# A change to a kernel

A Trainium2 kernel in raw Bass. Each change is traced through the code before it is run; then its result is given, and at the end why.

## The inputs

The reference program's inputs, by name, type and shape:

~~~text
x: float32 [16, 1024, 512]
ctx_1024: float32 [16, 64, 512]
fside_Bx16_0: float32 [16, 16]
L0_xattn_ln1_w: float32 [512]
L0_xattn_ln1_b: float32 [512]
L0_xattn_ln2_w: float32 [512]
L0_xattn_ln2_b: float32 [512]
L0_xattn_Wq: float32 [512, 1024]
L0_xattn_Wkv: float32 [512, 2048]
L0_xattn_Wout: float32 [1024, 512]
L0_ffn_weight: float32 [512, 512]
L0_ffn_aux_weight1: float32 [512, 512]
L0_ffn_aux_weight2: float32 [512, 512]
L0_ffn_bias: float32 [512]
~~~

## The kernel

This version passes the check below. Parts that the changes do not touch are left out, as marked.

~~~python
from contextlib import ExitStack
import numpy as np
import concourse.bass as bass
from concourse import mybir
F32 = mybir.dt.float32
F32R = mybir.dt.float32r
ALU = mybir.AluOpType
ACT = mybir.ActivationFunctionType
AX_XY = mybir.AxisListType.XY
P = 128
BANK = 512
EPS = 1e-5
B, ROWS, D = 16, 1024, 512
CTX, H, DH = 64, 16, 64
INNER = H * DH
PAIRS = H // 2
DC = D // P
TPB = ROWS // P
T = B * TPB
RING = 8
SCALE = DH ** -0.5
assert DH == CTX == P // 2 and D == BANK and INNER == 2 * BANK and TPB == 8 == RING
def build(nc, x, x_turned, ctx_rows, fs_cols, ln1_w, ln1_b, ln2_w, ln2_b, wqT, wkv, wout, ffn_wT, aux1T, aux2,
          ffn_bias, ident_in, out):
    p_scratch = nc.dram_tensor("p_scratch", (2, P, INNER), F32, kind="Internal").ap()
    bias_scratch = nc.dram_tensor("bias_scratch", (B, INNER), F32, kind="Internal").ap()
    x2_scratch = nc.dram_tensor("x2_scratch", (2, P, D), F32, kind="Internal").ap()
    m_scratch = nc.dram_tensor("m_scratch", (B, DC, 2, P, BANK), F32, kind="Internal").ap()
    wst_scratch = nc.dram_tensor("wst_scratch", (PAIRS * DC, P, 2, P), F32, kind="Internal").ap()
    kv_scratch = nc.dram_tensor("kv_scratch", (2, PAIRS, P, B, CTX), F32, kind="Internal").ap()
    x_t = x.rearrange("b (n p) d -> (b n) p d", p=P)
    xT_t = x_turned
    out_t = out.rearrange("b (n p) d -> (b n) p d", p=P)
    with ExitStack() as ctx:
        def sb(name, cols, dt=F32):
            return ctx.enter_context(nc.sbuf_tensor(name, [P, cols], dt))
        def sem(name):
            return ctx.enter_context(nc.semaphore(name))
# ... lines 39 to 43 left out
        W3_hi, W3_lo = sb("W3_hi", DC * D, F32R), sb("W3_lo", DC * D, F32R)
        bdv = sb("bdv", PAIRS * 2 * P, F32R)
        wst = [sb(f"wst{i}", 2 * P, F32R) for i in range(2)]
        evac = sb("evac", BANK)
        xT_hi, xT_lo = sb("xT_hi", D, F32R), sb("xT_lo", D, F32R)
        x2T_hi, x2T_lo = sb("x2T_hi", D, F32R), sb("x2T_lo", D, F32R)
        with nc.sbuf_tensor("stage_more", [P, 4 * D], F32) as stage_more:
            pass
        pT_hi, pT_lo = sb("pT_hi", INNER, F32R), sb("pT_lo", INNER, F32R)
        with nc.sbuf_tensor("bdk", [P, 8 * D], F32R) as bdk:
# ... lines 54 to 56 left out
        p_moved, x2_moved, turned = sb("p_moved", INNER), sb("x2_moved", D), sb("turned", D)
        ffn_bias_row = sb("ffn_bias_row", D)
        minus_half = sb("minus_half", 1)
        st1, st2 = sb("st1", 3), sb("st2", 3)
        eps1, eps2 = sb("eps1", 1), sb("eps2", 1)
        var1, var2 = sb("var1", 1), sb("var2", 1)
        rs1, rs2 = sb("rs1", 1), sb("rs2", 1)
# ... lines 64 to 67 left out
        def carve():
            at = [0]
            def take(cols):
                at[0] += cols
                assert at[0] <= 16 * D
                return area[:, at[0] - cols:at[0]]
            return take
# ... lines 75 to 86 left out
        xr = [take(D) for _ in range(4)]
        S = [take(INNER) for _ in range(2)]
        xT, hid = take(D), take(D)
        bias = take(INNER)
        xr = xr + [take(D) for _ in range(RING - 4)]
        banks = [ctx.enter_context(nc.psum_tensor(f"bank{i}", [P, BANK], F32)) for i in range(8)]
        S_ps = banks[0:2]
        tile_ps, junk_ps, O_ps, F_ps = banks[4:8]
# ... lines 95 to 97 left out
        def at_least(eng, s, n):
            if not isinstance(n, int) or n > 0:
                eng.wait_ge(s, n)
        def passes(eng, ps, pairs, wait_lo=None, last=True):
            n = 0
            for sh, _, mh, ml in pairs:
                for mv in (mh, ml):
                    mm = eng.matmul(ps, sh, mv, start=(n == 0), stop=False)
                    n += 1
            if wait_lo:
                wait_lo()
            for k, (_, sl, mh, _) in enumerate(pairs):
                mm = eng.matmul(ps, sl, mh, start=False, stop=(k == len(pairs) - 1))
            return mm
        RING_W = 5
# ... lines 113 to 117 left out
        WQ, WO = pairs_of(wqT), pairs_of(wout)
# ... lines 119 to 123 left out
        WK_FIRST = len(chunks)
        chunks += [(wk_v[0, k], M0_hi, M0_lo, k * 1024, "w3") for k in range(4)]
        WQ_FIRST = len(chunks)
        chunks += [(WQ[g], M1_hi, M1_lo, g * 1024, "w3") for g in range(4)]
        chunks += [(WO[g], Wo_hi, Wo_lo, g * 1024, "k") for g in range(4)]
        CHUNKS = len(chunks)
        turn_bank, prod_ps = banks[0:4], banks[4:8]
        CTX_TILES = B * CTX // P
# ... lines 132 to 155 left out
        s_const, s_ones, s_ident, s_ln1, s_rows = (sem(n) for n in ("s_const", "s_ones", "s_ident", "s_ln1", "s_rows"))
        s_stage = [sem(f"s_stage{i}") for i in range(RING_W)]
        s_ctx = [sem(f"s_ctx{i}") for i in range(3)]
        CENTERED = {c: n for n, c in enumerate((4, 5, *range(WQ_FIRST, WQ_FIRST + 4)))}
# ... lines 160 to 169 left out
        def evacuated(step, i):
            if step == "turn":
                cut = lambda y: y.rearrange("p (k r) -> p k r", k=DC)
                return [cut(y[:, :])[:, :, i * P:(i + 1) * P] for y in (N_hi, N_lo)] + [cut(turn_bank[i % 4][:])]
            hi, lo, col = (M1_hi, M1_lo, 2048) if step == "a12" else (W3_hi, W3_lo, 0)
            return [y[:, col + i * D:col + (i + 1) * D] for y in (hi, lo)] + [prod_ps[i][:]]
# ... lines 176 to 178 left out
            def load_chunk(c):
                at_least(sp, s_slo, c - RING_W + 1)
                dst, src = stage[c % RING_W], chunks[c][0]
                if len(src.shape) == 3:
                    dst = dst.rearrange("p (k n) -> p k n", k=2)
                sp.dma_start(dst, src).then_inc(s_stage[c % RING_W], 16)
            def load_row(row, dst, s):
                sp.dma_start(dst, row.rearrange("(a n) -> a n", a=1).to_broadcast([P, D])).then_inc(s, 16)
            def load_ctx(i):
                sp.dma_start(ctx_in[i % 3], ctx_t[i]).then_inc(s_ctx[i % 3], 16)
            def store_bias(k):
                half, p = k // 8, k % 8
                sp.wait_ge(s_kbo, k + 1)
                for h in range(2):
                    rows = bias_scratch[half * 8:half * 8 + 8].rearrange(
                        "b (q h s k j) -> q k h b s j", q=2, h=2, s=2, k=4)[p // 4, p % 4, h:h + 1]
                    sp.dma_start(rows, bias_out[k % 2][h * DH:h * DH + 1, :].rearrange("o (b s j) -> o b s j", b=8, s=2)).then_inc(s_kbst[k % 2], 16)
# ... lines 196 to 291 left out
        def bias_evacuate(act, k):
            act.wait_ge(s_kb, k + 1)
            at_least(act, s_kbst[k % 2], 32 * (k // 2))
            act.copy(bias_out[k % 2], kb_ps[k % 2][:]).then_inc(s_kbo, 1)
# ... lines 296 to 328 left out
        def setup_dve(dve):
# ... lines 330 to 334 left out
            for step, i in steps:
# ... lines 336 to 393 left out
                if step == "kv" and i >= 16:
# ... lines 395 to 404 left out
                    at_least(dve, s_kul, k - 1)
                    dve.tensor_tensor(by_batch(ku[k % 2]), by_batch(prod_ps[i % 4][:]), of_head(U_fac), ALU.mult).then_inc(s_ku, 1)
                    dve.wait_ge(s_kvst[i % 2], 16 * (i // 2))
                    dve.tensor_tensor(by_batch(kv_out[i % 2]), by_batch(prod_ps[i % 4][:]), of_head(F_fac),
                                      ALU.mult).then_inc(s_kvo, 1)
                if step == "k0":
                    dve.wait_ge(s_k0h, i + 1)
                    dve.tensor_tensor(k0_diag(1, i), k0_dense(i), k0_diag(0, i).bitcast(F32), ALU.subtract).then_inc(s_k0l, 1)
        def bias_sums(pe, k):
            pe.wait_ge(s_ones, 3)
            pe.wait_ge(s_kul, k + 1)
            at_least(pe, s_kbo, k - 1)
            pe.matmul(kb_ps[k % 2][:], head_ones, ku_hi[k % 2][:], start=True, stop=False)
            pe.matmul(kb_ps[k % 2][:], head_ones, ku_lo[k % 2][:], start=False, stop=True).then_inc(s_kb, 1)
        def setup_pe(pe):
            for step, i in pe_steps:
                if step == "mix":
                    ks = (2 * i, 2 * i + 1)
                    st = lambda y, k: y[:, k * D + m * P:k * D + (m + 1) * P]
                    mo = lambda y, k: y[:, k * D:(k + 1) * D]
                    pe.wait_ge(s_shi, 2 * i + 2)
                    for m in range(4):
                        for k in ks:
                            pe.matmul(prod_ps[m][:], st(M0_hi, k), mo(M1_hi, k), start=(k == 0), stop=False)
                    pe.wait_ge(s_slo, 2 * i + 2)
                    for m in range(4):
                        for k in ks:
                            pe.matmul(prod_ps[m][:], st(M0_hi, k), mo(M1_lo, k), start=False, stop=False)
                            mm = pe.matmul(prod_ps[m][:], st(M0_lo, k), mo(M1_hi, k), start=False, stop=(k == 3))
                        if i == 1:
                            mm.then_inc(s_a12[0], 1)
                if step == "w3":
                    if i == 0:
                        pe.wait_ge(s_slo, 6)
                        pe.wait_ge(s_a12[2], 4)
                    st = lambda y, k: y[:, 2048 + k * D + i * P:2048 + k * D + (i + 1) * P]
                    mo = lambda y, k: y[:, 2048 + k * D:2048 + (k + 1) * D]
                    passes(pe, prod_ps[i][:], [(st(M0_hi, k), st(M0_lo, k), mo(M1_hi, k), mo(M1_lo, k))
                                               for k in range(DC)]).then_inc(s_w3[0], 1)
                if step == "turn":
                    if i == 0:
                        pe.wait_ge(s_ident, 16)
                    at_least(pe, s_turn[2], i - 3)
                    pe.wait_ge(s_czb, i + 1)
                    for k in range(DC):
                        tr = pe.transpose(turn_bank[i % 4][:, k * P:(k + 1) * P], ctx_in[i % 3][:, k * P:(k + 1) * P], ident)
                    tr.then_inc(s_turn[0], 1)
                if step == "kv":
                    which, half, p = kv_where(i)
                    if i == 0:
                        pe.wait_ge(s_slo, WK_FIRST)
                    if i == 16:
                        pe.wait_ge(s_slo, WQ_FIRST)
                    if i in (0, 8):
                        pe.wait_ge(s_turn[2], 4 + 4 * half)
                    if i < 4:
                        pe.wait_ge(s_w3[2], i + 1)
                    else:
                        pe.wait_ge(s_kvo, i - 3)
                    w = (Wo_hi, Wo_lo) if which else (M0_hi, M0_lo)
                    st = lambda y, k: y[:, k * INNER + p * P:k * INNER + (p + 1) * P]
                    mo = lambda y, k: y[:, k * 1024 + half * BANK:k * 1024 + (half + 1) * BANK]
                    passes(pe, prod_ps[i % 4][:], [(st(w[0], k), st(w[1], k), mo(N_hi, k), mo(N_lo, k))
                                                   for k in range(DC)]).then_inc(s_kv, 1)
                if step == "kb":
                    bias_sums(pe, i)
        two = lambda name: [sem(f"{name}{i}") for i in range(2)]
        s_xin = [sem(f"s_xin{i}") for i in range(RING)]
        s_xout = [sem(f"s_xout{i}") for i in range(RING)]
        s_kin, s_vin = sem("s_kin"), sem("s_vin")
        s_xsum1, s_mean1, s_sq1, s_var1, s_rs1 = (sem(n) for n in ("s_xsum1", "s_mean1", "s_sq1", "s_var1", "s_rs1"))
        s_xsum2, s_mean2, s_sq2, s_var2, s_rs2 = (sem(n) for n in ("s_xsum2", "s_mean2", "s_sq2", "s_var2", "s_rs2"))
        s_x2w, s_x2r, s_x2t = sem("s_x2w"), sem("s_x2r"), sem("s_x2t")
        s_xT = sem("s_xT")
        s_xTh, s_xTl = sem("s_xTh"), sem("s_xTl")
        s_x2Th, s_x2Tl = sem("s_x2Th"), sem("s_x2Tl")
        s_sc, s_sb, s_mx, s_sub, s_ex = two("s_sc"), two("s_sb"), two("s_mx"), two("s_sub"), two("s_ex")
        s_sum, s_inv, s_p = two("s_sum"), two("s_inv"), two("s_p")
        s_pw, s_pr = two("s_pw"), sem("s_pr")
        s_pt, s_pTh, s_pTl = two("s_pt"), two("s_pTh"), two("s_pTl")
        s_o, s_x2, s_f, s_fb, s_th, s_y = (sem(n) for n in ("s_o", "s_x2", "s_f", "s_fb", "s_th", "s_y"))
        s_m, s_mh, s_ml = (sem(n) for n in ("s_m", "s_mh", "s_ml"))
        s_m1r = two("s_m1r")
        s_m1w = sem("s_m1w")
        s_k0in, s_kz, s_k0h, s_k0l, s_wstw = (sem(n) for n in ("s_k0in", "s_kz", "s_k0h", "s_k0l", "s_wstw"))
        s_wst, s_tw_half = two("s_wst"), two("s_tw_half")
        s_mt, s_tev, s_tw = sem("s_mt"), sem("s_tev"), sem("s_tw")
        s_land, s_lh, s_ll = sem("s_land"), sem("s_lh"), sem("s_ll")
        s_n, s_nh, s_nl = sem("s_n"), sem("s_nh"), sem("s_nl")
        s_bin = sem("s_bin")
        s_kh, s_kl = sem("s_kh"), sem("s_kl")
        s_vh, s_vp = sem("s_vh"), sem("s_vp")
        J2 = CTX // 2
        heads = lambda a: a.rearrange("p (h s k j) -> p h k s j", h=2, s=2, j=J2)
        half_of = lambda a, q: a[:, q * BANK:(q + 1) * BANK]
        H2 = H // 2
        def diag(bd, part, half):
            blocks = bd[half * DH:(half + 1) * DH, :].rearrange("p (q c) -> p q c", c=2 * P)
            return blocks[:, :, part * P + half * CTX:part * P + (half + 1) * CTX]
        def bd_cols(bd, p, part, n=1):
            return bd[:, (2 * p + part) * P:(2 * p + part + n) * P]
        def dense(y, half):
            return y[half * DH:(half + 1) * DH, :].rearrange("p (q j) -> p q j", j=CTX)
        def load_x(sp, u, r):
            at_least(sp, s_xout[r], 16 * (u // RING))
            if u in (2, 3):
                sp.wait_ge(s_m1w, 16 * 8)
            sp.dma_start(xr[r], x_t[bass.ds(u, 1), :, :].rearrange("o p d -> (o p) d")).then_inc(s_xin[r], 16)
        def load_xT(sp, u):
            at_least(sp, s_xTl, u)
            sp.dma_start(xT, xT_t[bass.ds(u, 1), :, :].rearrange("o p c -> (o p) c")).then_inc(s_xT, 16)
        def load_bias(sp, b):
            at_least(sp, s_sb[1], 8 * b)
            if b < 2:
                for w in s_kbst:
                    sp.wait_ge(w, 32 * (4 if b == 0 else 8))
            sp.dma_start(bias, bias_scratch[bass.ds(b, 1), :].to_broadcast([P, INNER])).then_inc(s_bin, 16)
        def x_loaded(eng, u, r):
            eng.wait_ge(s_xin[r], 2 * (u - r) + 16)
        def v_raw(b):
            return land if b else x2_moved
        def load_v(sp, b):
            at_least(sp, s_ll, min(8 * b + 1, T - TPB) if b else 0)
            src = kv_scratch[1].rearrange("q p b j -> b p q j")[bass.ds(b, 1)].rearrange("o p q j -> (o p) q j")
            sp.dma_start(v_raw(b)[:].rearrange("p (q j) -> p q j", j=CTX), src).then_inc(s_vin, 16)
        def diag_lo(dve, bd, s_hi, s_done, b):
            dve.wait_ge(s_hi, b + 1)
            for half in range(2):
                last = dve.tensor_tensor(diag(bd, 1, half), dense(v_raw(b), half), diag(bd, 0, half).bitcast(F32), ALU.subtract)
            last.then_inc(s_done, 1)
        def k0_diag(part, half):
            blocks = bdk[half * DH:(half + 1) * DH, part * 2048:(part + 1) * 2048].rearrange("p (n c) -> p n c", c=P)
            return blocks[:, :, half * CTX:(half + 1) * CTX]
        def k0_dense(half):
            return k0_raw[half * DH:(half + 1) * DH, :].rearrange("p (n j) -> p n j", j=CTX)
        def v_prepare_act(act, b):
            act.wait_ge(s_vin, 16 * b + 16)
            if b == 0:
                act.wait_ge(s_kb, 2 * PAIRS)
            at_least(act, s_n, 8 * b)
            for half in range(2):
                last = act.copy(diag(bdv, 0, half), dense(v_raw(b), half))
            last.then_inc(s_vh, 1)
        m_where = lambda c: ((c // 2) % 4, 2 * (c // 8) + c % 2)
        in_pairs = lambda a: a.rearrange("p (i a j) -> p i a j", i=2, j=J2)
        def m_ps(c, b):
            return m0_ps[c % 4][:].rearrange("p (i b a j) -> p i b a j", i=2, b=2, j=J2)[:, :, b]
        def m1_part(c):
            return m1_raw[c // 2][:, (c % 2) * 2 * P:(c % 2 + 1) * 2 * P]
        def m_part(y, c, dt=F32R):
            dc, g = m_where(c)
            cols = half_of(y[:, dc * INNER:(dc + 1) * INNER].bitcast(dt), g // 2)
            return cols.rearrange("p (a k j) -> p k a j", a=4, j=J2)[:, 2 * (g % 2):2 * (g % 2) + 2]
        def m_bank_read(pe, c):
            pe.wait_ge(s_ml, c + 1)
            pe.wait_ge(s_m1r[c % 2], c // 2 + 1)
        def fold_m_pe(pe):
            pe.wait_ge(s_k0l, 2)
            for c in range(16):
# ... lines 564 to 578 left out
                mm.then_inc(s_m, 1)
        def m1_read(eng, c, copy):
            copy(m1_part(c).rearrange("p (i a j) -> p i a j", i=2, j=J2), m_ps(c, 1)).then_inc(s_m1r[c % 2], 1)
        def m0_act(act):
            for c in range(16):
                act.wait_ge(s_m, c + 1)
                act.copy(m_part(M0_hi, c), m_ps(c, 0)).then_inc(s_mh, 1)
                if c % 2 == 0:
                    m1_read(act, c, act.copy)
# ... lines 588 to 596 left out
        def m0_dve(dve):
            for c in range(16):
                dve.wait_ge(s_mh, c + 1)
                if c % 2 == 0:
                    dve.wait_ge(s_m1r[0], c // 2 + 1)
                dve.tensor_tensor(m_part(M0_lo, c), m_ps(c, 0), m_part(M0_hi, c, F32), ALU.subtract).then_inc(s_ml, 1)
                if c % 2:
                    m1_read(dve, c, dve.tensor_copy)
        GROUPS = ((2, 2), (4, 4), (8, 4), (12, 4))
# ... lines 606 to 613 left out
        TILES = 4 * 32
        assert sorted(tile_at.values()) == list(range(TILES))
        def first_of_pair(t):
            return [tile_at[t, place] // 4 for place in "AC" if tile_at.get((t, place), 1) % 4 == 0]
        def load_wst(sp, n):
            if n < TILES:
                at_least(sp, s_mt, n - 1)
                sp.dma_start(wst[n % 2][:].bitcast(F32).rearrange("p (h d) -> p h d", h=2), wst_scratch[n % 32]).then_inc(s_wst[n % 2], 16)
        def load_k(sp, kp):
            if kp < TILES // 4:
                b0, nb = GROUPS[kp // 8]
                at_least(sp, s_kl, kp)
                for half in range(2):
                    sp.dma_start(k_raw[half * DH:(half + 1) * DH, 0:2 * nb * CTX].rearrange("e (h c) -> e h c", h=2),
                                 kv_scratch[0, kp % 8, :, b0:b0 + nb, :].rearrange("(h e) b j -> e h (b j)", h=2)).then_inc(s_kin, 16)
        def k_split_hi(act, kp):
            cols = slice(0, 2 * GROUPS[kp // 8][1] * CTX)
            act.wait_ge(s_kin, 32 * kp + 32)
            at_least(act, s_mt, 4 * kp)
            act.copy(k_hi[:, cols], k_raw[:, cols]).then_inc(s_kh, 1)
        def k_split_lo(eng, kp):
            cols = slice(0, 2 * GROUPS[kp // 8][1] * CTX)
            eng.wait_ge(s_kh, kp + 1)
            eng.tensor_tensor(k_lo[:, cols], k_raw[:, cols], k_hi[:, cols].bitcast(F32), ALU.subtract).then_inc(s_kl, 1)
        def tile_bufs(n):
            nb = GROUPS[n // 32][1]
            at = (n % 2) * 2 * P if nb == 2 else 0
            return nb, tile_ps[:, at:at + nb * P], evac[:, at:at + nb * P]
        def tile_pe(pe, n):
            nb, ps, _ = tile_bufs(n)
            pe.wait_ge(s_wst[n % 2], 16 * (n // 2) + 16)
            pe.wait_ge(s_kl, n // 4 + 1)
            at_least(pe, s_tev, n)
            for h in range(2):
                own = slice(h * nb * CTX, (h + 1) * nb * CTX)
                st = wst[n % 2][:, h * P:(h + 1) * P]
                pe.matmul(ps[:, own], st, k_hi[:, own], start=True, stop=False)
                mm = pe.matmul(ps[:, own], st, k_lo[:, own], start=False, stop=True)
            mm.then_inc(s_mt, 1)
        def tile_evacuate(act, n):
# ... lines 654 to 662 left out
            else:
                act.wait_ge(s_tw, 16 * (n - 32))
            act.copy(buf.rearrange("p (b h j) -> p h b j", b=nb, h=2), ps.rearrange("p (h b j) -> p h b j", h=2, b=nb)).then_inc(s_tev, 1)
        def tile_store(sp, n):
            nb, _, buf = tile_bufs(n)
            b0, p, dc = GROUPS[n // 32][0], n % 32 // 4, n % 4
            sp.wait_ge(s_tev, n + 1)
            sp.dma_start(m_scratch[b0:b0 + nb, dc, p // 4, :, (p % 4) * P:(p % 4 + 1) * P].rearrange("b d c -> d b c"),
                         buf.rearrange("p (b c) -> p b c", b=nb)).then_inc(s_tw_half[n % 2] if nb == 2 else s_tw, 16)
        def landed_in(t):
            if t < TPB:
                return t - 1 if t else None
            return t if t < T - TPB else None
        def load_land(sp, l):
            b, j = l // 8, l % 8
            at_least(sp, s_ll, l)
            if b and j == 1:
                sp.wait_ge(s_vp, b + 1)
            if j == 0:
                if b == 0:
                    sp.wait_ge(s_m1w, 16 * 8)
            if j % 4 == 0:
                stored = 16 * (j // 4 + 1)
                if b + 1 == 2:
                    for q in s_tw_half:
                        sp.wait_ge(q, 16 * stored // 2)
                if b + 1 in (4, 8, 12):
                    sp.wait_ge(s_tw, 16 * (32 * ((b + 1) // 4 - 1) + stored))
            sp.dma_start(land[:], m_scratch[b + 1, j % 4, j // 4]).then_inc(s_land, 16)
        def m_land(y, l):
            b, j = l // 8, l % 8
            return half_of(y[(b + 1) % 2][:, (j % 4) * INNER:(j % 4 + 1) * INNER], j // 4).rearrange("p (a k j) -> p a k j", a=4, k=4)
        land_raw = land[:].rearrange("p (k a j) -> p a k j", a=4, k=4)
        def land_hi(act, l):
            b = l // 8
            act.wait_ge(s_land, 16 * l + 16)
            at_least(act, s_sc[1], 8 * b)
            if l == 0:
                act.wait_ge(s_m, 16)
                act.wait_ge(s_wstw, 16 * 16)
            act.copy(m_land(M_hi, l), land_raw).then_inc(s_lh, 1)
        def land_lo(eng, l):
            eng.wait_ge(s_lh, l + 1)
            eng.tensor_tensor(m_land(M_lo, l), land_raw, m_land(M_hi, l).bitcast(F32), ALU.subtract).then_inc(s_ll, 1)
        def fold_banks(b8):
            return fold_ps if b8 else first_fold_ps
        def fold_n_pe(pe, b8, free):
            pe.wait_ge(s_vp, b8 // 8 + 1)
            use = fold_banks(b8)
            for p in range(PAIRS):
                if p < len(use):
                    free(p)
                else:
                    pe.wait_ge(s_nl, b8 + p - len(use) + 1)
                mo = lambda y: y[:, p * D:(p + 1) * D]
                passes(pe, use[p % len(use)][:], [(bd_cols(bdv, p, 0), bd_cols(bdv, p, 1), mo(Wo_hi), mo(Wo_lo))]).then_inc(s_n, 1)
        def fold_n_act(act, b8, cs):
            use = fold_banks(b8)
            for c in cs:
                act.wait_ge(s_n, b8 + c + 1)
                act.copy(n_cols(N_hi, c), use[c % len(use)][:]).then_inc(s_nh, 1)
        def fold_n_dve(dve, b8, cs):
            use = fold_banks(b8)
            for c in cs:
                dve.wait_ge(s_nh, b8 + c + 1)
                dve.tensor_tensor(n_cols(N_lo, c), use[c % len(use)][:], n_cols(N_hi, c).bitcast(F32), ALU.subtract).then_inc(s_nl, 1)
        n_cols = lambda y, c: y[:, c * D:(c + 1) * D]
        def layernorm_stats(act, src, st, var, eps, s_sum, s_mean, s_sq, s_var, s_rs, u, mul):
            act.activation(junk_ps[:], src, ACT.Identity, accum_out=st[:, 0:1]).then_inc(s_sum, 1)
            act.wait_ge(s_sum, u + 1)
            act.activation(st[:, 1:2], st[:, 0:1], ACT.Identity, scale=-1.0 / D).then_inc(s_mean, 1)
            act.wait_ge(s_mean, u + 1)
            act.activation(junk_ps[:], src, ACT.Square, bias=st[:, 1:2], accum_out=st[:, 2:3]).then_inc(s_sq, 1)
            act.wait_ge(s_sq, u + 1)
            at_least(act, s_rs, u)
            act.activation(var[:], st[:, 2:3], ACT.Identity, bias=eps[:], scale=mul / D).then_inc(s_var, 1)
        def ln1_stats(act, u, r):
            x_loaded(act, u, r)
            layernorm_stats(act, xr[r], st1, var1, eps1, s_xsum1, s_mean1, s_sq1, s_var1, s_rs1, u, 1.0 + EPS)
        def pow1(pool, u):
            pool.wait_ge(s_var1, u + 1)
            at_least(pool, s_sb[1], u)
            pool.tensor_tensor(rs1[:], var1[:], minus_half[:], ALU.pow).then_inc(s_rs1, 1)
        def xT_split_hi(act, u):
            act.wait_ge(s_xT, 16 * u + 16)
            if u == 0:
                act.wait_ge(s_kb, 2 * PAIRS)
            at_least(act, s_sc[1], u)
            act.copy(xT_hi[:], xT).then_inc(s_xTh, 1)
        def xT_split_lo(eng, u):
            eng.wait_ge(s_xTh, u + 1)
            at_least(eng, s_sc[1], u)
            eng.tensor_tensor(xT_lo[:], xT, xT_hi[:].bitcast(F32), ALU.subtract).then_inc(s_xTl, 1)
        def tile_of(u):
            return 0 <= u < T
        def slot_sp(sp, t, m):
            def store(place, u=t):
                if (u, place) in tile_at:
                    tile_store(sp, tile_at[u, place])
            def next_wst(place, u=t):
                if (u, place) in tile_at:
                    load_wst(sp, tile_at[u, place] + 2)
            def write_p(q):
                sp.wait_ge(s_p[q], t + 1)
                sp.dma_start(p_scratch[t % 2].rearrange("p (a q c) -> q p a c", a=4, q=2)[q],
                             half_of(S[t % 2], q).rearrange("p (a c) -> p a c", a=4)).then_inc(s_pw[q], 16)
# ... lines 769 to 772 left out
                load_x(sp, t + 2, (t + 2) % RING)
            if tile_of(t - 1):
                u = t - 1
                for q in range(2):
                    sp.wait_ge(s_pw[q], 16 * u + 16)
                at_least(sp, s_pt[1], u)
                for a in range(4):
                    src = p_scratch[u % 2].rearrange("(g r) (a w) -> a r g w", g=4, a=4)[a]
                    sp.dma_start(p_moved[a * J2:(a + 1) * J2, :].rearrange("p (g w) -> p g w", g=4), src).then_inc(s_pr, 16)
            if t == TPB:
                load_land(sp, t)
            store("D", t - 1)
            if tile_of(t - 3):
                u = t - 3
                sp.wait_ge(s_x2w, 16 * u + 16)
                at_least(sp, s_x2t, u)
                if u == 0:
                    sp.wait_ge(s_vp, 1)
                for a in range(4):
                    src = x2_scratch[u % 2].rearrange("(g r) (a c) -> a r g c", g=4, a=4)[a]
                    dst = x2_moved[a * J2:(a + 1) * J2, :].rearrange("p (g c) -> p g c", g=4)
                    sp.dma_start(dst, src).then_inc(s_x2r, 16)
            if tile_of(t - 5):
                u, r = t - 5, (t - 5) % RING
                sp.wait_ge(s_y, u + 1)
                sp.dma_start(out_t[bass.ds(u, 1), :, :].rearrange("o p d -> (o p) d"), xr[r]).then_inc(s_xout[r], 16)
            next_wst("A")
            for kp in first_of_pair(t):
                load_k(sp, kp + 1)
            if m == 0 and 0 < t < T:
                load_v(sp, t // TPB)
            elif 0 < t < TPB:
                load_land(sp, t)
            elif TPB <= t < T - TPB - 1:
                load_land(sp, t + 1)
            if m == TPB - 1 and t + 1 < T:
                load_bias(sp, (t + 1) // TPB)
            store("A")
            if t < T:
                write_p(0)
            next_wst("B")
            store("B")
            if t < T:
                write_p(1)
            if tile_of(t - 2):
                u = t - 2
                sp.wait_ge(s_x2, u + 1)
                sp.dma_start(x2_scratch[u % 2], xr[u % RING]).then_inc(s_x2w, 16)
            next_wst("C")
            store("C")
            if t == 0:
                load_land(sp, 0)
            elif m == 0 and t + 1 < T - TPB:
                load_land(sp, t + 1)
        def slot_pe(pe, t, m):
            M_hi_now, M_lo_now = M_hi[t // TPB % 2], M_lo[t // TPB % 2]
            st = lambda y, k: y[:, k * P:(k + 1) * P]
            def tile(place):
                if (t, place) in tile_at:
                    tile_pe(pe, tile_at[t, place])
# ... lines 833 to 835 left out
            if t < T:
                pe.wait_ge(s_xTh, t + 1)
                for q in range(2):
# ... lines 839 to 847 left out
                    passes(pe, S_ps[q][:], [(st(xT_hi, k), st(xT_lo, k), mo(M_hi_now, k), mo(M_lo_now, k)) for k in range(DC)],
                           (lambda: pe.wait_ge(s_xTl, t + 1)) if q == 0 else None).then_inc(s_sc[q], 1)
            tile("A")
            if t == 2:
                fold_n_pe(pe, 0, lambda p: pe.wait_ge(s_kvo, 4 * PAIRS))
            if tile_of(t - 2):
                u = t - 2
                at_least(pe, s_x2, u)
            for q in range(2):
                if tile_of(t - 2):
                    if m == 2:
                        pe.wait_ge(s_nl, u + 4 + 4 * q)
                    ks = range(4 * q, 4 * q + 4)
                    pe.wait_ge(s_pTh[q], u + 1)
                    for k in ks:
                        for mv in (N_hi, N_lo):
                            pe.matmul(O_ps[:], st(pT_hi, k), n_cols(mv, k), start=(k == 0 and mv is N_hi), stop=False)
                    pe.wait_ge(s_pTl[q], u + 1)
                    for k in ks:
                        mm = pe.matmul(O_ps[:], st(pT_lo, k), n_cols(N_hi, k), start=False, stop=(k == 7))
                    if q == 1:
                        mm.then_inc(s_o, 1)
                tile("BC"[q])
            if tile_of(t - 4):
                u = t - 4
                pe.wait_ge(s_x2Th, u + 1)
                at_least(pe, s_fb, u)
                mo = lambda y, k: y[:, k * D:(k + 1) * D]
                passes(pe, F_ps[:], [(st(x2T_hi, k), st(x2T_lo, k), mo(W3_hi, k), mo(W3_lo, k)) for k in range(DC)],
                       lambda: pe.wait_ge(s_x2Tl, u + 1)).then_inc(s_f, 1)
            if m == 1 and 1 < t < T:
                fold_n_pe(pe, t - 1, lambda p: pe.wait_ge(s_sb[p], t + 1) if p < 2 else None)
            tile("D")
        def slot_act(act, t, m):
            def evacuate(place, u=t):
                if (u, place) in tile_at:
                    tile_evacuate(act, tile_at[u, place])
            def exp(q):
                act.wait_ge(s_sub[q], t + 1)
                s = half_of(S[t % 2], q)
                act.activation(s, s, ACT.Exp).then_inc(s_ex[q], 1)
            def pT_hi_part(q, u):
                at_least(act, s_o, u)
                act.wait_ge(s_pt[q], u + 1)
                act.copy(half_of(pT_hi, q), turned[:]).then_inc(s_pTh[q], 1)
            if t > 1:
                for kp in first_of_pair(t):
                    k_split_hi(act, kp)
            if tile_of(t - 2):
                pT_hi_part(1, t - 2)
            if tile_of(t - 5):
                act.wait_ge(s_fb, t - 4)
                act.activation(hid, hid, ACT.Tanh).then_inc(s_th, 1)
            evacuate("D", t - 1)
            if tile_of(t - 4):
                u = t - 4
                act.wait_ge(s_x2, u + 1)
                layernorm_stats(act, xr[u % RING], st2, var2, eps2, s_xsum2, s_mean2, s_sq2, s_var2, s_rs2, u, 1.0)
                act.wait_ge(s_x2t, u + 1)
                at_least(act, s_f, u)
                act.copy(x2T_hi[:], turned[:]).then_inc(s_x2Th, 1)
            if landed_in(t) is not None:
                land_hi(act, landed_in(t))
            if t < T:
                exp(0)
            evacuate("A")
            if t == 0:
                xT_split_hi(act, 1)
            if t == 2:
                fold_n_act(act, 0, range(4))
            elif t + 1 < T:
                ln1_stats(act, t + 1, (t + 1) % RING)
            if t < T:
# ... lines 921 to 939 left out
        def slot_dve(dve, t, m):
            def read_scores(q):
                dve.wait_ge(s_sc[q], t + 1)
                if m == 0 and q == 0:
                    dve.wait_ge(s_bin, 2 * t + 16)
                if t == 0 and q == 0:
                    dve.wait_ge(s_m1w, 16 * 8)
                dve.wait_ge(s_rs1, t + 1)
                dve.scalar_tensor_tensor(out=half_of(S[t % 2], q), in0=S_ps[q][:], scalar=rs1[:, 0:1],
                                         in1=half_of(bias, q), op0=ALU.mult, op1=ALU.add).then_inc(s_sb[q], 1)
            def maximum(q):
                dve.wait_ge(s_sb[q], t + 1)
                dve.tensor_reduce(row_max[t % 2][:, q * H2:(q + 1) * H2], heads(half_of(S[t % 2], q)), AX_XY,
                                  ALU.max).then_inc(s_mx[q], 1)
            def inverse_sums(q):
                hs = slice(q * H2, (q + 1) * H2)
                dve.wait_ge(s_ex[q], t + 1)
                dve.tensor_reduce(row_sum[t % 2][:, hs], heads(half_of(S[t % 2], q)), AX_XY, ALU.add).then_inc(s_sum[q], 1)
                dve.wait_ge(s_sum[q], t + 1)
                sums = row_sum[t % 2][:, hs].rearrange("p (h k) -> p h k", h=2).unsqueeze(2).to_broadcast([P, 2, 2, 4])
                dve.reciprocal(row_inv[t % 2][:, q * H:(q + 1) * H].rearrange("p (h s k) -> p h s k", h=2, s=2),
                               sums).then_inc(s_inv[q], 1)
            def turn(blocks, done):
                dve.transpose(turned[:].rearrange("p (k g r) -> p k g r", k=4, g=4), blocks).then_inc(done, 1)
            def turn_p(q, u):
                dve.wait_ge(s_pr, 64 * u + 64)
                turn(p_moved[:].rearrange("p (g q k j) -> p q k g j", g=4, q=2, k=4)[:, q], s_pt[q])
            def pT_lo_part(q, u):
                at_least(dve, s_o, u)
                dve.wait_ge(s_pTh[q], u + 1)
                dve.tensor_tensor(half_of(pT_lo, q), turned[:], half_of(pT_hi, q).bitcast(F32),
                                  ALU.subtract).then_inc(s_pTl[q], 1)
            if tile_of(t - 2):
                dve.wait_ge(s_pTl[0], t - 1)
                turn_p(1, t - 2)
            if tile_of(t - 5):
                u = t - 5
                dve.wait_ge(s_f, u + 1)
                at_least(dve, s_y, u)
                dve.wait_ge(s_rs2, u + 1)
                dve.scalar_tensor_tensor(out=hid, in0=F_ps[:], scalar=rs2[:, 0:1], in1=ffn_bias_row[:],
                                         op0=ALU.mult, op1=ALU.add).then_inc(s_fb, 1)
            if tile_of(t - 2):
                pT_lo_part(1, t - 2)
            if tile_of(t - 4):
                u = t - 4
                dve.wait_ge(s_x2r, 64 * u + 64)
                dve.wait_ge(s_pTl[1], min(t - 1, T))
                turn(x2_moved[:].rearrange("p (g k j) -> p k g j", g=4, j=J2), s_x2t)
            if t < T:
                read_scores(0)
                maximum(0)
            if tile_of(t - 4):
                u = t - 4
                dve.wait_ge(s_x2Th, u + 1)
                at_least(dve, s_f, u)
                dve.tensor_tensor(x2T_lo[:], turned[:], x2T_hi[:].bitcast(F32), ALU.subtract).then_inc(s_x2Tl, 1)
            if t < T:
                read_scores(1)
                maximum(1)
            if t == 1:
                diag_lo(dve, bdv, s_vh, s_vp, 0)
            if t < T:
                inverse_sums(0)
            if t == 2:
                fold_n_dve(dve, 0, range(4))
            if t < T:
                inverse_sums(1)
            if t == 2:
                fold_n_dve(dve, 0, range(4, 8))
            if tile_of(t - 2):
                u = t - 2
                dve.wait_ge(s_o, u + 1)
                dve.tensor_tensor(xr[u % RING], O_ps[:], xr[u % RING], ALU.add).then_inc(s_x2, 1)
            if tile_of(t - 1):
                if t >= 4:
                    dve.wait_ge(s_x2Tl, t - 3)
                elif t >= 2:
                    dve.wait_ge(s_pTl[1], t - 1)
                turn_p(0, t - 1)
                pT_lo_part(0, t - 1)
# ... lines 1021 to 1024 left out
        def slot_pool(pool, t, m):
            def subtract_maximum(q):
                pool.wait_ge(s_mx[q], t + 1)
                for h in range(2):
                    s = half_of(S[t % 2], q)[:, h * 256:(h + 1) * 256].rearrange("p (s k j) -> p s k j", s=2, j=J2)
                    row = row_max[t % 2][:, q * H2 + 4 * h:q * H2 + 4 * h + 4].unsqueeze(1).unsqueeze(3)
                    last = pool.tensor_tensor(s, s, row.to_broadcast([P, 2, 4, J2]), ALU.subtract)
                last.then_inc(s_sub[q], 1)
            def normalise(q):
                pool.wait_ge(s_inv[q], t + 1)
                s = half_of(S[t % 2], q).rearrange("p (c j) -> p c j", j=J2)
                inv = row_inv[t % 2][:, q * H:(q + 1) * H].unsqueeze(2).to_broadcast([P, H, J2])
                pool.tensor_tensor(s, s, inv, ALU.mult).then_inc(s_p[q], 1)
            if t > 1:
                for kp in first_of_pair(t):
                    k_split_lo(pool, kp)
            if tile_of(t - 5):
                u = t - 5
                pool.wait_ge(s_th, u + 1)
                pool.tensor_tensor(xr[u % RING], xr[u % RING], hid, ALU.add).then_inc(s_y, 1)
            if t < T:
                subtract_maximum(0)
            if landed_in(t) is not None:
                land_lo(pool, landed_in(t))
            if t < T:
                subtract_maximum(1)
            if t == 0:
                xT_split_lo(pool, 1)
            if t < T:
# ... lines 1054 to 1061 left out
            if tile_of(t - 4):
                u = t - 4
                pool.wait_ge(s_var2, u + 1)
                at_least(pool, s_fb, u)
                pool.tensor_tensor(rs2[:], var2[:], minus_half[:], ALU.pow).then_inc(s_rs2, 1)
            if t == TPB - 1:
                land_lo(pool, t)
        def run(eng, slot):
            for t in range(T + 5):
                slot(eng, t, t % TPB)
        with nc.Block() as block:
            @block.sync
            def _(sp):
                setup_sp(sp)
                run(sp, slot_sp)
                for r in range(RING):
                    sp.wait_ge(s_xout[r], 16 * (T // RING))
            @block.tensor
            def _(pe):
                setup_pe(pe)
                pe.wait_ge(s_slo, CHUNKS)
                fold_m_pe(pe)
                run(pe, slot_pe)
            @block.scalar
            def _(act):
                setup_act(act)
                m0_act(act)
                run(act, slot_act)
            @block.vector
            def _(dve):
                setup_dve(dve)
                m0_dve(dve)
                xT_split_lo(dve, 0)
                run(dve, slot_dve)
            @block.gpsimd
            def _(pool):
                setup_pool(pool)
                run(pool, slot_pool)
def kernel(x, ctx_1024, fside_Bx16_0, L0_xattn_ln1_w, L0_xattn_ln1_b, L0_xattn_ln2_w, L0_xattn_ln2_b,
# ... lines 1101 to 1123 left out
    args = [nc.dram_tensor(f"{name}_dram", a.shape, mybir.dt.from_np(a.dtype), kind="ExternalInput").ap()
            for name, a in arrays.items()]
    out = nc.dram_tensor("y_dram", (B, ROWS, D), F32, kind="ExternalOutput").ap()
# ... lines 1127 to 1130 left out
~~~

## The check

Each version is built for the chip and then run in the instruction-level simulator with its race detector on. The run must end, and the outputs must be finite and agree with the reference within bounds. A version can fail by a data race, a semaphore race, a deadlock, NaN or inf, wrong values, a read of memory that it has not written, or a refusal by the build. The simulator fills memory that was never written with NaN and refuses most reads of bytes that still belong to an earlier tile.

## Change 1, to the kernel above

~~~diff
--- before.py
+++ after.py
@@ -492,6 +492,9 @@
         s_land, s_lh, s_ll = sem("s_land"), sem("s_lh"), sem("s_ll")
         s_n, s_nh, s_nl = sem("s_n"), sem("s_nh"), sem("s_nl")
         s_bin = sem("s_bin")
+        s_x2a, s_x2n = sem("s_x2a"), sem("s_x2n")
+        s_fl, s_fbl, s_thl, s_last = (sem(n) for n in ("s_fl", "s_fbl", "s_thl", "s_last"))
+        s_yl = two("s_yl")
         s_kh, s_kl = sem("s_kh"), sem("s_kl")
         s_vh, s_vp = sem("s_vh"), sem("s_vp")
         J2 = CTX // 2
@@ -753,6 +756,14 @@
             eng.wait_ge(s_xTh, u + 1)
             at_least(eng, s_sc[1], u)
             eng.tensor_tensor(xT_lo[:], xT, xT_hi[:].bitcast(F32), ALU.subtract).then_inc(s_xTl, 1)
+        LAST = T - 1
+        ident2, x2_apart, hid_last = evac[:, 0:P], p_moved[:, 0:D], xT
+        F_last = (F_ps, O_ps)
+        last_half = lambda a, h: a[:, h * (D // 2):(h + 1) * (D // 2)]
+        def x2T_of(u):
+            return (xT_hi, xT_lo) if u == LAST - 1 else (x2T_hi, x2T_lo)
+        def F_of(u):
+            return S_ps[0] if u == LAST - 1 else F_ps
         def tile_of(u):
             return 0 <= u < T
         def slot_sp(sp, t, m):
@@ -782,7 +793,10 @@
             if t == TPB:
                 load_land(sp, t)
             store("D", t - 1)
-            if tile_of(t - 3):
+            if t == T - TPB:
+                sp.wait_ge(s_tw, 16 * (TILES - 32))
+                sp.dma_start(ident2, ident_in).then_inc(s_ident, 16)
+            if tile_of(t - 3) and t - 3 < LAST:
                 u = t - 3
                 sp.wait_ge(s_x2w, 16 * u + 16)
                 at_least(sp, s_x2t, u)
@@ -792,7 +806,12 @@
                     src = x2_scratch[u % 2].rearrange("(g r) (a c) -> a r g c", g=4, a=4)[a]
                     dst = x2_moved[a * J2:(a + 1) * J2, :].rearrange("p (g c) -> p g c", g=4)
                     sp.dma_start(dst, src).then_inc(s_x2r, 16)
-            if tile_of(t - 5):
+            if t - 5 == LAST:
+                r = LAST % RING
+                for h in range(2):
+                    sp.wait_ge(s_yl[h], 1)
+                    sp.dma_start(last_half(out_t[LAST], h), last_half(xr[r], h)).then_inc(s_last, 16)
+            elif tile_of(t - 5):
                 u, r = t - 5, (t - 5) % RING
                 sp.wait_ge(s_y, u + 1)
                 sp.dma_start(out_t[bass.ds(u, 1), :, :].rearrange("o p d -> (o p) d"), xr[r]).then_inc(s_xout[r], 16)
@@ -814,7 +833,7 @@
             store("B")
             if t < T:
                 write_p(1)
-            if tile_of(t - 2):
+            if tile_of(t - 2) and t - 2 < LAST:
                 u = t - 2
                 sp.wait_ge(s_x2, u + 1)
                 sp.dma_start(x2_scratch[u % 2], xr[u % RING]).then_inc(s_x2w, 16)
@@ -868,13 +887,28 @@
                     if q == 1:
                         mm.then_inc(s_o, 1)
                 tile("BC"[q])
+            if t - 3 == LAST:
+                pe.wait_ge(s_ident, 32)
+                pe.wait_ge(s_x2a, 1)
+                pe.wait_ge(s_sb[1], T)
+                for k in range(DC):
+                    tr = pe.transpose(S_ps[1][:, k * P:(k + 1) * P], x2_apart[:, k * P:(k + 1) * P], ident2)
+                tr.then_inc(s_x2n, 1)
             if tile_of(t - 4):
                 u = t - 4
+                x2T = x2T_of(u)
                 pe.wait_ge(s_x2Th, u + 1)
-                at_least(pe, s_fb, u)
-                mo = lambda y, k: y[:, k * D:(k + 1) * D]
-                passes(pe, F_ps[:], [(st(x2T_hi, k), st(x2T_lo, k), mo(W3_hi, k), mo(W3_lo, k)) for k in range(DC)],
-                       lambda: pe.wait_ge(s_x2Tl, u + 1)).then_inc(s_f, 1)
+                if u == LAST - 1:
+                    pe.wait_ge(s_sb[0], T)
+                elif u == LAST:
+                    pe.wait_ge(s_fb, u - 1)
+                else:
+                    at_least(pe, s_fb, u)
+                for h in range(2 if u == LAST else 1):
+                    mo = lambda y, k: last_half(y[:, k * D:(k + 1) * D], h) if u == LAST else y[:, k * D:(k + 1) * D]
+                    passes(pe, last_half(F_last[h][:], h) if u == LAST else F_of(u)[:],
+                           [(st(x2T[0], k), st(x2T[1], k), mo(W3_hi, k), mo(W3_lo, k)) for k in range(DC)],
+                           lambda: pe.wait_ge(s_x2Tl, u + 1)).then_inc(s_fl if u == LAST else s_f, 1)
             if m == 1 and 1 < t < T:
                 fold_n_pe(pe, t - 1, lambda p: pe.wait_ge(s_sb[p], t + 1) if p < 2 else None)
             tile("D")
@@ -895,17 +929,40 @@
                     k_split_hi(act, kp)
             if tile_of(t - 2):
                 pT_hi_part(1, t - 2)
-            if tile_of(t - 5):
+            def x2T_hi_part(u):
+                if u == LAST:
+                    act.wait_ge(s_x2n, 1)
+                else:
+                    act.wait_ge(s_x2t, u + 1)
+                if u == LAST - 1:
+                    act.wait_ge(s_sc[1], T)
+                else:
+                    at_least(act, s_f, min(u, LAST - 1))
+                act.copy(x2T_of(u)[0][:], S_ps[1][:] if u == LAST else turned[:]).then_inc(s_x2Th, 1)
+            def ln2_stats(u):
+                act.wait_ge(s_x2, u + 1)
+                layernorm_stats(act, xr[u % RING], st2, var2, eps2, s_xsum2, s_mean2, s_sq2, s_var2, s_rs2, u, 1.0)
+            if t - 3 == LAST:
+                act.wait_ge(s_x2, T)
+                act.copy(x2_apart.rearrange("p (k a j) -> p a k j", k=4, a=4),
+                         xr[LAST % RING].rearrange("p (a k j) -> p a k j", a=4, k=4)).then_inc(s_x2a, 1)
+            if t - 4 == LAST - 1:
+                x2T_hi_part(LAST - 1)
+            if t - 5 == LAST:
+                for h in range(2):
+                    act.wait_ge(s_fbl, h + 1)
+                    act.activation(last_half(hid_last, h), last_half(hid_last, h), ACT.Tanh).then_inc(s_thl, 1)
+            elif tile_of(t - 5):
                 act.wait_ge(s_fb, t - 4)
                 act.activation(hid, hid, ACT.Tanh).then_inc(s_th, 1)
             evacuate("D", t - 1)
-            if tile_of(t - 4):
-                u = t - 4
-                act.wait_ge(s_x2, u + 1)
-                layernorm_stats(act, xr[u % RING], st2, var2, eps2, s_xsum2, s_mean2, s_sq2, s_var2, s_rs2, u, 1.0)
-                act.wait_ge(s_x2t, u + 1)
-                at_least(act, s_f, u)
-                act.copy(x2T_hi[:], turned[:]).then_inc(s_x2Th, 1)
+            if tile_of(t - 4) and t - 4 < LAST:
+                ln2_stats(t - 4)
+                if t - 4 < LAST - 1:
+                    x2T_hi_part(t - 4)
+            if t - 4 == LAST - 1:
+                x2T_hi_part(LAST)
+                ln2_stats(LAST)
             if landed_in(t) is not None:
                 land_hi(act, landed_in(t))
             if t < T:
@@ -972,28 +1029,48 @@
             if tile_of(t - 2):
                 dve.wait_ge(s_pTl[0], t - 1)
                 turn_p(1, t - 2)
-            if tile_of(t - 5):
+            def turn_x2(u):
+                dve.wait_ge(s_x2r, 64 * u + 64)
+                dve.wait_ge(s_pTl[1], min(u + 3, T))
+                if u == LAST - 1:
+                    dve.wait_ge(s_x2Tl, u)
+                turn(x2_moved[:].rearrange("p (g k j) -> p k g j", g=4, j=J2), s_x2t)
+            def x2T_lo_part(u):
+                hi, lo = x2T_of(u)
+                dve.wait_ge(s_x2Th, u + 1)
+                if u != LAST - 1:
+                    at_least(dve, s_f, min(u, LAST - 1))
+                dve.tensor_tensor(lo[:], S_ps[1][:] if u == LAST else turned[:], hi[:].bitcast(F32), ALU.subtract).then_inc(s_x2Tl, 1)
+            if t - 4 == LAST - 1:
+                turn_x2(LAST - 1)
+                x2T_lo_part(LAST - 1)
+            if t - 5 == LAST:
+                for h in range(2):
+                    dve.wait_ge(s_fl, h + 1)
+                    dve.wait_ge(s_rs2, T)
+                    dve.scalar_tensor_tensor(out=last_half(hid_last, h), in0=last_half(F_last[h][:], h), scalar=rs2[:, 0:1],
+                                             in1=last_half(ffn_bias_row[:], h), op0=ALU.mult, op1=ALU.add).then_inc(s_fbl, 1)
+                dve.wait_ge(s_thl, 2)
+                y = last_half(xr[LAST % RING], 1)
+                dve.tensor_tensor(y, y, last_half(hid_last, 1), ALU.add).then_inc(s_yl[1], 1)
+            elif tile_of(t - 5):
                 u = t - 5
                 dve.wait_ge(s_f, u + 1)
                 at_least(dve, s_y, u)
                 dve.wait_ge(s_rs2, u + 1)
-                dve.scalar_tensor_tensor(out=hid, in0=F_ps[:], scalar=rs2[:, 0:1], in1=ffn_bias_row[:],
+                dve.scalar_tensor_tensor(out=hid, in0=F_of(u)[:], scalar=rs2[:, 0:1], in1=ffn_bias_row[:],
                                          op0=ALU.mult, op1=ALU.add).then_inc(s_fb, 1)
+            if t - 4 == LAST - 1:
+                x2T_lo_part(LAST)
             if tile_of(t - 2):
                 pT_lo_part(1, t - 2)
-            if tile_of(t - 4):
-                u = t - 4
-                dve.wait_ge(s_x2r, 64 * u + 64)
-                dve.wait_ge(s_pTl[1], min(t - 1, T))
-                turn(x2_moved[:].rearrange("p (g k j) -> p k g j", g=4, j=J2), s_x2t)
+            if tile_of(t - 4) and t - 4 < LAST - 1:
+                turn_x2(t - 4)
             if t < T:
                 read_scores(0)
                 maximum(0)
-            if tile_of(t - 4):
-                u = t - 4
-                dve.wait_ge(s_x2Th, u + 1)
-                at_least(dve, s_f, u)
-                dve.tensor_tensor(x2T_lo[:], turned[:], x2T_hi[:].bitcast(F32), ALU.subtract).then_inc(s_x2Tl, 1)
+            if tile_of(t - 4) and t - 4 < LAST - 1:
+                x2T_lo_part(t - 4)
             if t < T:
                 read_scores(1)
                 maximum(1)
@@ -1038,7 +1115,11 @@
             if t > 1:
                 for kp in first_of_pair(t):
                     k_split_lo(pool, kp)
-            if tile_of(t - 5):
+            if t - 5 == LAST:
+                pool.wait_ge(s_thl, 1)
+                y = last_half(xr[LAST % RING], 0)
+                pool.tensor_tensor(y, y, last_half(hid_last, 0), ALU.add).then_inc(s_yl[0], 1)
+            elif tile_of(t - 5):
                 u = t - 5
                 pool.wait_ge(s_th, u + 1)
                 pool.tensor_tensor(xr[u % RING], xr[u % RING], hid, ALU.add).then_inc(s_y, 1)
@@ -1075,7 +1156,8 @@
                 setup_sp(sp)
                 run(sp, slot_sp)
                 for r in range(RING):
-                    sp.wait_ge(s_xout[r], 16 * (T // RING))
+                    sp.wait_ge(s_xout[r], 16 * (T // RING - (r == LAST % RING)))
+                sp.wait_ge(s_last, 32)
             @block.tensor
             def _(pe):
                 setup_pe(pe)
~~~

### Trace

1. The hunks, in order.
 - Semaphores: adds s_x2a, s_x2n, s_fl, s_fbl, s_thl, s_last and the pair s_yl.
 - Names: LAST = 127; ident2 = evac[:, 0:128]; x2_apart = p_moved[:, 0:512]; hid_last = xT; F_last = (F_ps, O_ps). x2T_of(126) is (xT_hi, xT_lo) and F_of(126) is S_ps[0].
 - SP: loads ident2 at t=120. Tile 127 loses its x2_scratch store and its x2_moved load. Its output goes out as two halves at t=132.
 - PE: at t=130 transposes x2_apart into S_ps[1]. F of 126 goes to S_ps[0]. F of 127 is two halves in two banks.
 - ACT: adds the x2_apart copy and reorders x2T_hi, statistics and tanh for 126 and 127.
 - DVE: moves the turn of 126 and the split of 126 and 127, and takes the last halves.
 - Pool: adds half 0 of tile 127.
 - End: s_xout waits change and s_last is waited.

2. Semaphore space. The later printed list holds about 96, with the setup ones before it. Eight more stay below the 256 on the core, of which some are reserved. No SBUF or PSUM is allocated.

3. ident2. Do tile stores still read evac at t=120? SP waits `s_tw, 16 * (TILES - 32)` = 1536. Tiles 32..127 are 96 stores of 16, so 1536 is reachable and means all of them. The load_land calls for batch 12 (l=88..95) already waited for 16*(64+32)=1536, so nothing hangs. The half-width stores were waited at batch 2: 256 per parity, 16 tiles each. Every ACT write of evac preceded its store through s_tev. s_ident was waited at 16 in setup, and PE now waits 32. The first load's line is not printed, but `wait_ge(s_ident, 16)` fits one DMA.

4. p_moved as x2_apart. ACT copies at t=130 after `act.wait_ge(s_x2, T)`. The last reader is DVE's turn_p(1, 127) at t=129. ACT waited for s_pt[1] of 127 in pT_hi_part, and s_x2=128 comes later on DVE. The DMA writes were covered by s_pr 64*128, which DVE waited for. Closed by `act.wait_ge(s_x2, T)`.

5. Is the layout the same? Old path: partition a*32+r holds group g and columns k,j, and the 32x32 turn gives turned[a*32+j, k, g*32+r] = x2[g*32+r, a*128+k*32+j]. New path: x2_apart[row, k, a, j] = x2[row, a*128+k*32+j], and transposing chunk k puts it at partition a*32+j, column row. These are identical, so W3 still fits. The transpose is fp32 into PSUM, as in setup. The ACT pattern is partition plus three dims, like the evacuate copy.

6. PE at t=130. It waits s_ident 32, s_x2a 1 and `s_sb[1], T`, so S_ps[1] has been read. F of 126 waits s_x2Th 127 and `s_sb[0], T`, so S_ps[0] is free. The two are different banks. S_ps[1] is then read by ACT after s_x2n and by DVE after s_x2Th 128, so those two readers never share the bank at once.

7. x2T of 126 in xT_hi/xT_lo. ACT waits `s_sc[1], T`, so PE has finished scores 127. PE had waited s_xTl 128 within them, before their lo-stationary matmuls, so Pool's read of xT_hi and its write of xT_lo are done. DVE's xT_lo write follows s_x2Th 127. Left-out lines of slot_act and slot_pool hold later xT splits; nothing printed places one past T.

8. turned at t=130. turn_x2(126) waits s_x2r 64*127, s_pTl[1] min(129,128)=128 and s_x2Tl 126. The last covers both readers of x2T 125. For ordinary u, u+3 equals the old t-1. x2T_lo_part(126) reads turned after the ACT copy that waited s_x2t 127.

9. x2T_hi/lo of 127. Old reader is F of 125. s_f≥min(127,126)=126 covers it on ACT and on DVE. s_x2Th goes 127, 128, and s_x2Tl likewise, each from one engine in order.

10. Does the t=130 slot lock up? ACT: x2_apart (needs DVE t=129), x2T_hi(126) (needs turn_x2), tanh 125 (s_fb 126), ln2_stats(126), x2T_hi(127) (s_x2n), ln2_stats(127) (s_rs2≥127). DVE: turn_x2(126), x2T_lo(126), hid 125 (s_f 126 from t=129, s_y 125, s_rs2 126), x2T_lo(127). PE: transposes after s_x2a, then F of 126. Pool: th 126, y 126, rs2 of 126 after s_var2 127 and s_fb 126, giving s_rs2=127. Each need is met by something earlier; no cycle. SP's x2_moved load of 126 at t=129 needs s_x2w 16*127, whose store was issued at t=128.

11. Statistics back to back on ACT. Formerly a s_fb wait stood between ln2_stats(u) and ln2_stats(u+1). Now Square of 127 rewrites st2[:,2:3], which the var activation of 126 read. Is that read ordered? Square follows `act.wait_ge(s_sum, u + 1)` at 128, an increment by a later ACT instruction than the var one, and the Trainium skill calls ScalarE's queue strict FIFO. FIFO alone speaks of issue, but v_prepare_act also lets one increment on the last of two ACT copies stand for both, and that kernel passes the detector. st2[:,0:1] and [:,1:2] are covered by the waits s_mean 127 and s_sq 127. var2 is covered by s_rs2≥127.

12. F of 127 at t=131. F_ps: last reader is hid 125, and `pe.wait_ge(s_fb, u - 1)` = 126 covers it. O_ps: last reader is the x2 add of 127, covered through s_x2a. Two banks are used, so DVE reading F_ps while PE writes O_ps is no collision, and each start clears bits only in its own bank. Operands are 256 columns. s_fl reaches 2.

13. t=131 and 132. hid 126 waits s_f 127, s_y 126 and s_rs2 127, then s_fb=127. Pool's rs2 of 127 waits s_var2 128 and s_fb 127, both reached. At t=132 DVE waits s_fl and `s_rs2, T`, and writes hid_last = xT. xT's last readers, ACT and Pool splits of 127, precede the end of PE's scores and thus s_fl. ACT's tanh waits s_fbl h+1 per half. DVE issues both halves before waiting s_thl 2, so no cycle. Pool takes half 0 after s_thl 1 and DVE half 1. xr[7] was last read by ACT's statistics, earlier on ACT than s_thl.

14. Counts at the end. SP at t=131 waits s_y 127, reached. s_xout[7] gets 15 stores, 240 = 16*(16-1); load_x for u=127 needs 16*15 too. s_last gets 32 and is waited only whole. s_yl[0] comes from Pool and s_yl[1] from DVE.

15. Operands: scalar_tensor_tensor reads one PSUM input, Pool touches only SBUF, and each DMA touches only DRAM and SBUF. Lambdas over h and u run at once, inside their trip.

16. Weighing. No fault was found. The riskiest accesses are the reused st2 column of step 11, closed by the s_sum wait, and x2_apart over p_moved, closed by `act.wait_ge(s_x2, T)`. What remains open is unseen setup around s_ident and left-out xT guards. The forecast is that the version passes.

Verdict before the run: it passes the check (chance of passing: 86 in 100).

### Result

The version passed the check. It also gave the right result on a Trainium2 chip.

## Why change 1 passed

A near version failed with a data race:

~~~text
PsumBankConflict: PSUM bank conflict (core 0): DVE READ(bank7) and the earlier PE WRITE(bank7) both use PSUM bank 7, partitions 0-31, and nothing orders them: the earlier instruction is PE instruction #9232 and engine DVE is only synchronized with PE instructions through #9220.
Prior Instruction I-15903 :  PE Matmult out=[dt.float32@bank7_set+256:[[512, 128], [1, 256]]] in=[dt.float32r@W3_hi_set+1792:[[2048, 128], [1, 256]], dt.float32r@x2T_lo_set+384:[[512, 128], [1, 128]]] start_tensor_calc=False stop_tensor_calc=True tile_size=(128, 128) tile_position=(0, 0)  update:S[s_fl]++1
[cut]
~~~

From that version to this one:

~~~diff
--- before.py
+++ after.py
@@ -759,4 +759,5 @@
         LAST = T - 1
         ident2, x2_apart, hid_last = evac[:, 0:P], p_moved[:, 0:D], xT
+        F_last = (F_ps, O_ps)
         last_half = lambda a, h: a[:, h * (D // 2):(h + 1) * (D // 2)]
         def x2T_of(u):
@@ -906,5 +907,5 @@
                 for h in range(2 if u == LAST else 1):
                     mo = lambda y, k: last_half(y[:, k * D:(k + 1) * D], h) if u == LAST else y[:, k * D:(k + 1) * D]
-                    passes(pe, last_half(F_ps[:], h) if u == LAST else F_of(u)[:],
+                    passes(pe, last_half(F_last[h][:], h) if u == LAST else F_of(u)[:],
                            [(st(x2T[0], k), st(x2T[1], k), mo(W3_hi, k), mo(W3_lo, k)) for k in range(DC)],
                            lambda: pe.wait_ge(s_x2Tl, u + 1)).then_inc(s_fl if u == LAST else s_f, 1)
@@ -1048,5 +1049,5 @@
                     dve.wait_ge(s_fl, h + 1)
                     dve.wait_ge(s_rs2, T)
-                    dve.scalar_tensor_tensor(out=last_half(hid_last, h), in0=last_half(F_ps[:], h), scalar=rs2[:, 0:1],
+                    dve.scalar_tensor_tensor(out=last_half(hid_last, h), in0=last_half(F_last[h][:], h), scalar=rs2[:, 0:1],
                                              in1=last_half(ffn_bias_row[:], h), op0=ALU.mult, op1=ALU.add).then_inc(s_fbl, 1)
                 dve.wait_ge(s_thl, 2)
~~~

The most breakable place is the last tile's F product. PE writes it as two halves, and DVE takes half 0 after `dve.wait_ge(s_fl, h + 1)` with h=0, while PE may still be on half 1.

The near version put both halves in `F_ps`, which is bank7. The printed PE write is at `bank7_set+256`, half 1, and it updates `s_fl`. DVE was synchronised only through #9220 and that write is #9232. The 12 between them are one `passes` call: 8 hi-stationary matmuls plus 4 lo-stationary. The DVE instruction is not named, but it is likely the half-0 `scalar_tensor_tensor`. Its columns are disjoint from the write, yet the bank and partitions are shared.

The message states the rule by bank and partitions. The Trainium skill's PSUM page agrees: two engines on one bank and quadrant collide even at disjoint columns.

`F_last = (F_ps, O_ps)` sends half 1 to bank6 and half 0 to bank7, so the overlap touches separate banks. Both banks are free. `pe.wait_ge(s_fb, u - 1)` = 126 covers hid 125's read of `F_ps`. ACT's `act.wait_ge(s_x2, T)`, then `s_x2a`, covers the last read of `O_ps`. By the time DVE reads half 1 it has waited for `s_fl` 2. In the kernel before, one full product and `s_f` ordered the single read.

The trace in hindsight. The forecast was right. Step 12 decided it: it named the overlap of DVE reading `F_ps` with PE writing `O_ps`, and gave the waits that free both banks. Step 11 rested on a later ACT increment covering the earlier read of `st2[:, 2:3]`. The simulator's race detector accepted it, and the chip run gave the right result without proving that order on every run. Step 3 inferred the unprinted first `s_ident` load, and step 7 rested on left-out lines in slot_act and slot_pool. The pass shows no fault from either on this run.

To carry over. When one PSUM result is split so that an engine reads the first part while PE writes the next, check that the parts lie in different banks, since disjoint columns do not help, and that each bank's previous reader is waited for.
